# A change to a kernel

A Trainium2 kernel in Tile for eight cores. Each change is traced through the code before it is run; then its result is given, and at the end why.

## The reference

~~~python
import numpy as np
import jax
import jax.numpy as jnp
def _softmax(x, axis=-1):
    return jax.nn.softmax(x, axis=axis)
def _gelu(x):
    return jax.nn.gelu(x, approximate=True)
def _silu(x):
    return jax.nn.silu(x)
def _sigmoid(x):
    return jax.nn.sigmoid(x)
def _layernorm(x, axis=-1, eps=1e-05):
    m = jnp.mean(x, axis=axis, keepdims=True)
    v = jnp.var(x, axis=axis, keepdims=True)
    return (x - m) / jnp.sqrt(v + eps)
def _scatter_add(tgt, idx, src, axis=0):
    return tgt.at[idx].add(src)
def _segment_sum(src, seg, n):
    return jax.ops.segment_sum(src, seg, n)
kernel_name = 'mk_prb_d1_jaxref_r4_0041d0'
def setup_float32(seed: int=0):
    np.random.seed(seed)
    _w = jnp.asarray
    def _L0_attn_setup():
        import jax, jax.numpy as jnp
        import numpy as np
        D_MODEL = 256
        NUM_HEADS = 16
        HEAD_DIM = D_MODEL // NUM_HEADS
        key = jax.random.key(0)
        ks = jax.random.split(key, 5)
        B, S = (1, 1024)
        scale = 0.02
        return {'x': jax.random.normal(ks[0], (B, S, D_MODEL), dtype=jnp.float32), 'w_q': jax.random.normal(ks[1], (D_MODEL, D_MODEL), dtype=jnp.float32) * scale, 'w_k': jax.random.normal(ks[2], (D_MODEL, D_MODEL), dtype=jnp.float32) * scale, 'w_v': jax.random.normal(ks[3], (D_MODEL, D_MODEL), dtype=jnp.float32) * scale, 'w_o': jax.random.normal(ks[4], (D_MODEL, D_MODEL), dtype=jnp.float32) * scale}
    _L0_attn_in = _L0_attn_setup()
    def _L0_ffn_setup():
        import jax, jax.numpy as jnp
        import numpy as np
        BLOCK = 32
        BETA = 4.0
        RANGE_SCALE = 0.5
        FP4_MAX = 6.0
        TINY = 1e-30
        def _fp4_round(a):
            e = jnp.clip(jnp.floor(jnp.log2(jnp.maximum(a, TINY))), 0.0, 2.0)
            step = jnp.exp2(e - 1.0)
            return jnp.round(a / step) * step
        def mxfp4_pseudo_quant(x, delta, block_size=BLOCK, beta=BETA, range_scale=RANGE_SCALE):
            shp = x.shape
            xb = x.reshape(-1, block_size)
            amax = jnp.max(jnp.abs(xb), axis=-1, keepdims=True)
            e = jnp.floor(jnp.log2(jnp.maximum(amax, TINY)))
            scale = jnp.where(amax > 0, jnp.exp2(e - 2.0), 1.0)
            d = range_scale * jnp.tanh(beta * delta)
            scale = scale * jnp.exp2(d)
            xs = xb / scale
            q = jnp.sign(xs) * _fp4_round(jnp.clip(jnp.abs(xs), 0.0, FP4_MAX))
            y = scale * (xs + jax.lax.stop_gradient(q - xs))
            return y.reshape(shp)
        key = jax.random.key(0)
        ks = jax.random.split(key, 5)
        B, S, D_IN, D_OUT = (4, 2048, 256, 256)
        x = jax.random.normal(ks[0], (B, S, D_IN), dtype=jnp.float32)
        weight = jax.random.normal(ks[1], (D_OUT, D_IN), dtype=jnp.float32) * 0.02
        bias = jax.random.normal(ks[2], (D_OUT,), dtype=jnp.float32) * 0.02
        delta_w = jax.random.normal(ks[3], (D_OUT, D_IN // BLOCK), dtype=jnp.float32) * 0.01
        delta_act = jax.random.normal(ks[4], (1,), dtype=jnp.float32) * 0.01
        return {'x': x, 'weight': weight, 'bias': bias, 'delta_w': delta_w, 'delta_act': delta_act}
    _L0_ffn_in = _L0_ffn_setup()
    _d = {'L0_attn_x': _L0_attn_in['x'], 'L0_attn_w_q': _L0_attn_in['w_q'], 'L0_attn_w_k': _L0_attn_in['w_k'], 'L0_attn_w_v': _L0_attn_in['w_v'], 'L0_attn_w_o': _L0_attn_in['w_o'], 'L0_ffn_weight': _L0_ffn_in['weight'], 'L0_ffn_bias': _L0_ffn_in['bias'], 'L0_ffn_delta_w': _L0_ffn_in['delta_w'], 'L0_ffn_delta_act': _L0_ffn_in['delta_act']}
    _x0 = _d['L0_attn_x']
    _d['L0_attn_x'] = jax.random.normal(jax.random.fold_in(jax.random.key(0), 1), (4, 2048, 256), dtype=_x0.dtype)
    del _x0
    return _d
def reference_float32(L0_attn_x, L0_attn_w_q, L0_attn_w_k, L0_attn_w_v, L0_attn_w_o, L0_ffn_weight, L0_ffn_bias, L0_ffn_delta_w, L0_ffn_delta_act):
    def _L0_attn_ref(x, w_q, w_k, w_v, w_o):
        import jax, jax.numpy as jnp
        import numpy as np
        D_MODEL = 256
        NUM_HEADS = 16
        HEAD_DIM = D_MODEL // NUM_HEADS
        B, S, _ = x.shape
        q = x @ w_q.T
        k = x @ w_k.T
        v = x @ w_v.T
        q = q.reshape(B, S, NUM_HEADS, HEAD_DIM)
        k = k.reshape(B, S, NUM_HEADS, HEAD_DIM)
        v = v.reshape(B, S, NUM_HEADS, HEAD_DIM)
        scale = HEAD_DIM ** (-0.5)
        scores = jnp.einsum('bqhd,bkhd->bhqk', q, k) * scale
        weights = jax.nn.softmax(scores, axis=-1)
        out = jnp.einsum('bhqk,bkhd->bqhd', weights, v)
        concat = out.reshape(B, S, D_MODEL)
        return concat @ w_o.T
    def _L0_ffn_ref(x, weight, bias, delta_w, delta_act):
        import jax, jax.numpy as jnp
        import numpy as np
        BLOCK = 32
        BETA = 4.0
        RANGE_SCALE = 0.5
        FP4_MAX = 6.0
        TINY = 1e-30
        def _fp4_round(a):
            e = jnp.clip(jnp.floor(jnp.log2(jnp.maximum(a, TINY))), 0.0, 2.0)
            step = jnp.exp2(e - 1.0)
            return jnp.round(a / step) * step
        def mxfp4_pseudo_quant(x, delta, block_size=BLOCK, beta=BETA, range_scale=RANGE_SCALE):
            shp = x.shape
            xb = x.reshape(-1, block_size)
            amax = jnp.max(jnp.abs(xb), axis=-1, keepdims=True)
            e = jnp.floor(jnp.log2(jnp.maximum(amax, TINY)))
            scale = jnp.where(amax > 0, jnp.exp2(e - 2.0), 1.0)
            d = range_scale * jnp.tanh(beta * delta)
            scale = scale * jnp.exp2(d)
            xs = xb / scale
            q = jnp.sign(xs) * _fp4_round(jnp.clip(jnp.abs(xs), 0.0, FP4_MAX))
            y = scale * (xs + jax.lax.stop_gradient(q - xs))
            return y.reshape(shp)
        x_q = mxfp4_pseudo_quant(x, delta_act)
        w_q = mxfp4_pseudo_quant(weight, delta_w.reshape(-1, 1))
        return jnp.einsum('bsd,od->bso', x_q, w_q) + bias
    x = L0_attn_x
    xn = _layernorm(x, axis=-1)
    x = x + _L0_attn_ref(xn, L0_attn_w_q, L0_attn_w_k, L0_attn_w_v, L0_attn_w_o) + _L0_ffn_ref(xn, L0_ffn_weight, L0_ffn_bias, L0_ffn_delta_w, L0_ffn_delta_act)
    return x
_drawn_inputs = setup_float32
def setup_float32(seed=0):
    import zlib
    import numpy as np
    out = dict(_drawn_inputs(seed))
    spreads = {}
    factors = {'L0_attn_w_q': 8.0,
     'L0_attn_w_k': 8.0,
     'L0_attn_w_v': 8.0,
     'L0_attn_w_o': 8.0,
     'L0_ffn_bias': 12.967,
     'L0_ffn_delta_w': 31.44}
    for name, (base, spread) in spreads.items():
        noise = np.random.default_rng([zlib.crc32(name.encode()), seed]).standard_normal(out[name].shape)
        drawn = base * np.exp(spread * noise) if base else spread * noise
        out[name] = jnp.asarray(drawn.astype(out[name].dtype))
    for name, factor in factors.items():
        out[name] = (out[name] * factor).astype(out[name].dtype)
    return out
def setup_inputs():
    return {k: jnp.asarray(v).astype(jnp.bfloat16) for k, v in setup_float32(0).items()}
def reference(**inputs):
    out = reference_float32(**{k: v.astype(jnp.float32) for k, v in inputs.items()})
    return jax.tree.map(lambda v: v.astype(jnp.bfloat16), out)
~~~

## The kernel

This version passes the check below. Lines that stand in the diff are not repeated here, as marked.

~~~python
import math
import concourse.bass as bass
import concourse.tile as tile
from concourse import mybir
F32 = mybir.dt.float32
BF16 = mybir.dt.bfloat16
I16 = mybir.dt.int16
I32 = mybir.dt.int32
ALU = mybir.AluOpType
ACTF = mybir.ActivationFunctionType
AX = mybir.AxisListType
N_CORES = 8
# ... lines 13 to 27 stand in the diff
    nc = tc.nc
    out = outs[0]
    xf = ins["L0_attn_x"][:, :, :].flatten_outer_dims()
# ... lines 31 to 46 stand in the diff
    for g in range(4):
        base = own0 if g < 2 else oth0
        rows = xf[bass.ds(base + (g % 2) * 512, 512), :]
        nc.sync.dma_start(
            out=x_sb[:, g * 4 : g * 4 + 4, :],
            in_=rows.rearrange("(t p) d -> p t d", p=128),
        )
    wraw = {}
    for nm in ("w_k", "w_q", "w_v", "w_o"):
        t = cst.tile([128, 2, D], BF16, name=nm)
        nc.scalar.dma_start(out=t[:], in_=ins["L0_attn_" + nm][:, :].rearrange("(c p) i -> p c i", p=128))
        wraw[nm] = t
    nc.scalar.preload_act_table_set("natural_log_exp_and_others")
    wf_raw = cst.tile([128, 2, D], BF16, name="wf_raw")
    nc.sync.dma_start(out=wf_raw[:], in_=ins["L0_ffn_weight"][:, :].rearrange("(c p) i -> p c i", p=128))
    dw = cst.tile([128, 2, 8], BF16, name="dw")
    nc.sync.dma_start(out=dw[:], in_=ins["L0_ffn_delta_w"][:, :].rearrange("(c p) i -> p c i", p=128))
    bias_sb = cst.tile([1, D], BF16, name="bias_sb")
    nc.sync.dma_start(out=bias_sb[:], in_=ins["L0_ffn_bias"][:].rearrange("(a i) -> a i", a=1))
    da = cst.tile([128, 1], BF16, name="da")
    nc.sync.dma_start(out=da[:], in_=ins["L0_ffn_delta_act"][:].rearrange("(a i) -> a i", a=1).to_broadcast([128, 1]))
    ones_f = cst.tile([128, 128], F32, name="ones_f")
    nc.vector.memset(ones_f[:], 1.0)
    id_f = cst.tile([128, 128], F32, name="id_f")
    ident = cst.tile([128, 128], BF16, name="ident")
    for dst in (ident, id_f):
        nc.gpsimd.affine_select(out=dst[:], in_=ones_f[:], compare_op=ALU.is_equal, fill=0.0, base=0,
                                pattern=[[-1, 128]], channel_multiplier=1)
    eps_t = cst.tile([128, 1], F32, name="eps_t")
    nc.vector.memset(eps_t[:], 1e-5)
    tiny_t = cst.tile([128, 1], F32, name="tiny_t")
    nc.vector.memset(tiny_t[:], 1e-18)
    wqt = cst.tile([128, 2, HEADS, 32], BF16, name="wqt")
    wkt = cst.tile([128, 2, HEADS, 32], BF16, name="wkt")
    e_k = cst.tile([128, 1], F32, name="e_k")
# ... lines 82 to 96 stand in the diff
    xt = cst.tile([128, 2, 2048], BF16, name="xt")
    def bn(g):
        sts = []
        for t in range(4 * g, 4 * g + 4):
            sts.append(wrk.tile([128, 6], F32, tag="bn", name="st", bufs=8))
            nc.vector.bn_stats(sts[-1][:], x_sb[:, t, :])
        for t in range(4):
            nc.vector.bn_aggr(mv[:, 4 * g + t, :], sts[t][:])
    xns = {}
    def normalize(g):
        sl = slice(4 * g, 4 * g + 4)
        lnv = wrk.tile([128, 4], F32, tag="lnv", name="lnv")
        nc.scalar.activation(lnv[:], mv[:, sl, 1], ACTF.Ln, bias=eps_t[:])
        nc.scalar.activation(rstd[:, sl], lnv[:], ACTF.Exp, scale=-0.5)
        nc.vector.scalar_tensor_tensor(nbias[:, sl], mv[:, sl, 0], -1.0, rstd[:, sl], op0=ALU.mult, op1=ALU.mult)
        xns[g] = wrk.tile([128, 4, D], BF16, tag="xn", name="xn_bf", bufs=2)
        for t in range(4 * g, 4 * g + 4):
            eng = nc.vector if t % 4 < 3 else nc.gpsimd
            eng.tensor_scalar(xns[g][:, t - 4 * g, :], x_sb[:, t, :], rstd[:, t : t + 1], nbias[:, t : t + 1],
                              op0=ALU.mult, op1=ALU.add)
    def transpose_x(g):
        tp = misc_ps([128, 2, 512], BF16)
        for i in range(4):
            for fc in range(2):
                nc.tensor.transpose(tp[:, fc, i * 128 : (i + 1) * 128],
                                    xns[g][:, i, fc * 128 : (fc + 1) * 128], ident[:])
        nc.scalar.copy(xt[:, :, g * 512 : (g + 1) * 512], tp[:])
    def transpose_w(src):
        tp = misc_ps([128, 2, D], BF16)
        for fc in range(2):
            for c in range(2):
                nc.tensor.transpose(tp[:, fc, c * 128 : (c + 1) * 128], src[:, c, fc * 128 : (fc + 1) * 128], ident[:])
        return tp
    def simple_t(nm):
        t = cst.tile([128, 2, D], BF16, name=nm + "t")
        nc.scalar.copy(t[:], transpose_w(wraw[nm])[:])
        return t
    def pad_heads(dst, src):
        for fc in range(2):
            nc.gpsimd.tensor_copy(dst[:, fc, :, 0:16], src[:, fc, :].rearrange("p (h d) -> p h d", h=HEADS))
    k2 = cst.tile([128, 16, HEADS], F32, name="k2")
    q2 = cst.tile([128, 8, HEADS], F32, name="q2")
    def norms2(wt, t2, dst):
        ps = misc_ps([128, 2, D])
        for i in range(2):
            t = 2 * t2 + i
            for fc in range(2):
                nc.tensor.matmul(ps[:, i, :], lhsT=xt[:, fc, t * 128 : (t + 1) * 128], rhs=wt[:, fc, :],
                                 start=fc == 0, stop=fc == 1)
        sq = wrk.tile([128, 2, D], F32, tag="sq", name="sq", bufs=4)
        nc.scalar.activation(sq[:], ps[:], ACTF.Square)
        return lambda: nc.vector.tensor_reduce(dst, sq[:].rearrange("p t (h d) -> p t h d", h=HEADS), axis=AX.X,
                                               op=ALU.add)
    def norms_k(t2):
        return norms2(wkf, t2, k2[:, 2 * t2 : 2 * t2 + 2, :])
    def norms_q(t2):
        return norms2(wqf, t2, q2[:, 2 * t2 : 2 * t2 + 2, :])
    lnk = cst.tile([128, HEADS], F32, name="lnk")
    lnq = cst.tile([128, 8, HEADS], F32, name="lnq")
    def shifts():
        kmx = cst.tile([128, HEADS], F32, name="kmx")
        nc.vector.tensor_reduce(kmx[:], k2[:].rearrange("p t h -> p h t"), axis=AX.X, op=ALU.max)
        tp = misc_ps([16, 128])
        yield
        nc.tensor.transpose(tp[:], kmx[:], id_f[:])
        km1 = cst.tile([16, 1], F32, name="km1")
        nc.vector.tensor_reduce(km1[:], tp[:], axis=AX.X, op=ALU.max)
        kd = cst.tile([16, 16], F32, name="kd")
        nc.vector.tensor_scalar_mul(kd[:], id_f[0:16, 0:16], km1[:])
        kb = misc_ps([128, 16])
        nc.tensor.matmul(kb[:], lhsT=ones_f[0:16, :], rhs=kd[:], start=True, stop=True)
        yield
        nc.scalar.activation(lnk[:], kb[:], ACTF.Ln, bias=tiny_t[:])
# ... lines 170 to 237 stand in the diff
    bn(0)
    wkf = simple_t("w_k")
    wqf = simple_t("w_q")
    pad_heads(wkt, wkf)
    pad_heads(wqt, wqf)
    normalize(0)
    bn(1)
    wvt = simple_t("w_v")
    transpose_x(0)
    normalize(1)
    reds = [norms_k(0), norms_q(0), norms_k(1), norms_q(1)]
    bn(2)
    transpose_x(1)
    for f in reds:
        f()
    normalize(2)
    reds = [norms_k(2), norms_q(2), norms_k(3), norms_q(3)]
    bn(3)
    transpose_x(2)
    proj_v(0, "act")
    proj_v(1, "act")
    for f in reds:
        f()
    normalize(3)
    reds = [norms_k(4), norms_k(5)]
    proj_v(2, "act")
    proj_v(3, "act")
    transpose_x(3)
    for f in reds:
        f()
    nc.scalar.activation(lnq[:], q2[:], ACTF.Ln, bias=tiny_t[:])
    nc.vector.tensor_reduce(e_k[:], id_f[:, 16:128:32], axis=AX.X, op=ALU.add)
    for f in [norms_k(6), norms_k(7)]:
# ... lines 271 to 294 stand in the diff
        mgf = wrk.tile([128, n], F32, tag="mgf", name="mgf", bufs=1)
        nc.vector.tensor_scalar(mgf[:], mg[:].bitcast(F32), 1.0, 1.5 * 2.0**22, op0=ALU.max, op1=ALU.mult)
        nc.gpsimd.tensor_add(xs, xs, mgf[:])
        nc.gpsimd.tensor_sub(dst_q, xs, mgf[:])
        yield
        yield
    def block_scale(src3, nb, scale_out, inv_out, fac):
        am = wrk.tile([128, nb], F32, tag="am", name="am")
        nc.vector.tensor_reduce(am[:], src3, axis=AX.X, op=ALU.max, apply_absolute_value=True)
        nc.vector.tensor_scalar_max(am[:], am[:], 1e-30)
        ei = wrk.tile([128, nb], I32, tag="ei", name="ei")
        nc.vector.tensor_single_scalar(ei[:], am[:].bitcast(I32), 0x7F800000, op=ALU.bitwise_and)
        nc.vector.tensor_scalar_mul(scale_out, ei[:].bitcast(F32), 0.25)
        sf = wrk.tile([128, nb], F32, tag="sf", name="sf")
        if fac is None:
            nc.vector.tensor_copy(sf[:], scale_out)
        elif fac.shape[-1] == 1:
            nc.vector.tensor_scalar_mul(sf[:], scale_out, fac)
        else:
            nc.vector.tensor_mul(sf[:], scale_out, fac)
        nc.vector.reciprocal(inv_out, sf[:])
        return sf
    def exp2_tanh(dst, src, n):
        a = wrk.tile([128, n], F32, tag="et", name="et")
        nc.scalar.activation(a[:], src, ACTF.Exp, scale=8.0)
        nc.vector.tensor_scalar_add(a[:], a[:], 1.0)
        nc.vector.reciprocal(a[:], a[:])
        nc.vector.tensor_scalar(a[:], a[:], -LN2, 0.5 * LN2, op0=ALU.mult, op1=ALU.add)
        nc.scalar.activation(dst, a[:], ACTF.Exp)
    fac_a = cst.tile([128, 1], F32, name="fac_a")
    exp2_tanh(fac_a[:], da[:], 1)
    fac_w = cst.tile([128, 16], F32, name="fac_w")
    exp2_tanh(fac_w[:], dw[:].rearrange("p c b -> p (c b)"), 16)
    wfq = cst.tile([128, 2, D], BF16, name="wfq")
    wft = cst.tile([128, 2, D], BF16, name="wft")
    def ffn_weight():
        n = 2 * D
        w32 = wrk.tile([128, n], F32, tag="xs", name="w32", bufs=2)
        src3 = wf_raw[:].rearrange("p c (b k) -> p (c b) k", k=32)
        sc = wrk.tile([128, 16], F32, tag="sc", name="sc")
        inv = wrk.tile([128, 16], F32, tag="inv", name="inv")
        sf = block_scale(src3, 16, sc[:], inv[:], fac_w[:])
        nc.vector.tensor_scalar_mul(sf[:], sf[:], fac_a[:])
        w3 = w32[:].rearrange("p (b k) -> p b k", k=32)
        nc.gpsimd.tensor_mul(w3, src3, inv[:].unsqueeze(2).to_broadcast([128, 16, 32]))
        yield
        yield
        yield
        nc.vector.tensor_scalar(w32[:], w32[:], 6.0, -6.0, op0=ALU.min, op1=ALU.max)
        q = wrk.tile([128, n], F32, tag="q", name="q", bufs=2)
        yield from fp4_quant(w32[:], q[:], n)
        nc.gpsimd.tensor_mul(wfq[:].rearrange("p c (b k) -> p (c b) k", k=32), q[:].rearrange("p (b k) -> p b k", k=32),
                             sf[:].unsqueeze(2).to_broadcast([128, 16, 32]))
        yield
        yield
        yield True
        nc.vector.tensor_copy(wft[:], transpose_w(wfq)[:])
        yield
    xq_t = cst.tile([128, 2, OWN], BF16, name="xq_t")
    def ffn_act(t2):
        n = 2 * D
        xs = wrk.tile([128, n], F32, tag="xs", name="xs", bufs=2)
        for i in range(2):
            t = 2 * t2 + i
            nc.gpsimd.tensor_scalar(xs[:, i * D : (i + 1) * D], x_sb[:, t, :], rstd[:, t : t + 1], nbias[:, t : t + 1],
                                    op0=ALU.mult, op1=ALU.add)
        yield
        x3 = xs[:].rearrange("p (b k) -> p b k", k=32)
        sc = wrk.tile([128, 16], F32, tag="sc", name="sc")
        inv = wrk.tile([128, 16], F32, tag="inv", name="inv")
        block_scale(x3, 16, sc[:], inv[:], fac_a[:])
        nc.gpsimd.tensor_mul(x3, x3, inv[:].unsqueeze(2).to_broadcast([128, 16, 32]))
        yield
        yield
        yield
        nc.vector.tensor_scalar(xs[:], xs[:], 6.0, -6.0, op0=ALU.min, op1=ALU.max)
        q = wrk.tile([128, n], F32, tag="q", name="q", bufs=2)
        yield from fp4_quant(xs[:], q[:], n)
        xq = wrk.tile([128, n], BF16, tag="xq", name="xq", bufs=2)
        nc.gpsimd.tensor_mul(xq[:].rearrange("p (b k) -> p b k", k=32), q[:].rearrange("p (b k) -> p b k", k=32),
                             sc[:].unsqueeze(2).to_broadcast([128, 16, 32]))
        yield
        yield True
        tp = misc_ps([128, 2, D], BF16)
        for fc in range(2):
            for i in range(2):
                nc.tensor.transpose(tp[:, fc, i * 128 : (i + 1) * 128],
# ... lines 382 to 488 stand in the diff
    def out_tile(qb, c):
        tp = misc_ps([128, 2, 128], BF16)
        for fc in range(2):
            nc.tensor.transpose(tp[:, fc, :], attn[qb][:, c, fc * 128 : (fc + 1) * 128], ident[:])
        at = wrk.tile([128, 2, 128], BF16, tag="at", name="at")
        nc.vector.tensor_copy(at[:], tp[:])
        yield
        tok = slice((qb * 4 + c) * 128, (qb * 4 + c + 1) * 128)
        ps = misc_ps([128, D])
        for fc in range(2):
            nc.tensor.matmul(ps[:], lhsT=xq_t[:, fc, tok], rhs=wft[:, fc, :], start=fc == 0, stop=False)
        nc.tensor.matmul(ps[:], lhsT=ones512[:], rhs=bias_sb[:], start=False, stop=False)
        for fc in range(2):
            nc.tensor.matmul(ps[:], lhsT=at[:, fc, :], rhs=wot[:, fc, :], start=False, stop=fc == 1)
        nc.vector.tensor_add(mine[qb][:, c, :], ps[:], x_sb[:, qb * 4 + c, :])
        yield
    def send(qb):
        with tc.collective(replica_groups=[list(range(N_CORES))], shared_outs=[every[qb][:]], sems=1) as cc:
            (recv,) = cc.sems
            inc = cc.remote_dma_broadcast_einops(
                every[qb][:].rearrange("p r c d -> p r (c d)"), mine[qb][:].rearrange("p c d -> p (c d)"),
                remote_sem=recv, repeat="R p f -> S p R f")
            cc.wait_inc(recv, inc, acquire=[every[qb][:]])
        for r in range(N_CORES):
            nc.sync.dma_start(out=out_v[qb][:, r, :, :], in_=every[qb][:, r, :, :])
# ... lines 514 to 526 stand in the diff
        for c in range(4):
            for _ in out_tile(0, c):
                yield True
        send(0)
        while True:
            yield
    side = side_work()
# ... lines 534 to 540 stand in the diff
            if g + 1 < ng:
# ... lines 542 to 574 stand in the diff
                pass
    region.__exit__(None, None, None)
    send(1)
    for pl in pools:
        pl.release()
~~~

## The check

Each version is built for the chip and then run in the instruction-level simulator with its race detector on. The run must end, and the outputs must be finite and agree with the reference within bounds. A version can fail by a data race, a semaphore race, a deadlock, NaN or inf, wrong values, a read of memory that it has not written, or a refusal by the build. The simulator fills memory that was never written with NaN and refuses most reads of bytes that still belong to an earlier tile. Tile gives a tile its slot at its first write; tiles of one tag take their slots in the order in which the code first writes them, while other ready work may be reordered; a deadlock over slots is found when the kernel is built. The race detector takes semaphore waits and drains, with what follows from them, as order. Queue order serves between TensorE's matmuls and transposes, except in the row-tile case below; on another engine it does not order a compute instruction's write after an earlier compute instruction's read, whatever the distance. It also counts as data races, when nothing orders them, two engines on one PSUM bank and 32-partition quadrant, reads included; two matmuls from different row tiles of one tiling mode into one bank and quadrant; and two Pool instructions in which different Q7 cores both read or both write the same 16 partitions, the cores being counted from each operand's start partition. A wait on an engine's compute instruction covers its earlier compute instructions. Most reads of SBUF or PSUM bytes last written under another tensor's name are refused, padding included.

## Change 1, to the kernel above

~~~diff
--- before.py
+++ after.py
@@ -13,15 +13,15 @@
 HEADS, HD, D = 16, 16, 256
 OWN = 1024
 NKT = 16
-NPAIR = 8
+NHG = 4
 LN2 = math.log(2.0)
 QSCALE = 0.25 * 128.0 / LN2
 EXP_SCALE = LN2 / 128.0
 MARGIN = 70.0
 SHIFTS = (0, 43, 85)
 Y_BIAS = 16045.7606
-D_HALVES = (((0, 0),), ((1, 1),), ((0, 0),), ((1, 0), (1, 1)), ((0, 1),), ((1, 0),), ((0, 1),), ((1, 0), (1, 1)))
-D_LIST = [(2 * i + c, j) for i, g in enumerate(D_HALVES) for c, j in g]
+SKIPS = (5, 10, 15)
+SKIP_BLOCKS = (0, 1, 2, 4, 5)
 def input_shard_spec():
     return {"L0_attn_x": (("core_a", "core_b"), None, None)}
 def kernel(tc, ins, outs):
@@ -31,16 +31,14 @@
     pid = nc.sync.partition_id()
     cst = tc.alloc_tile_pool(name="cst", bufs=1)
     wrk = tc.alloc_tile_pool(name="wrk", bufs=3)
-    pp = tc.alloc_tile_pool(name="pp", bufs=20)
+    pp = tc.alloc_tile_pool(name="pp", bufs=8)
     pd = tc.alloc_tile_pool(name="pd", bufs=4)
-    ps_a = tc.alloc_tile_pool(name="ps_a", bufs=5, space=bass.MemoryType.PSUM)
-    ps_d = tc.alloc_tile_pool(name="ps_d", bufs=2, space=bass.MemoryType.PSUM)
-    ps_o = tc.alloc_tile_pool(name="ps_o", bufs=1, space=bass.MemoryType.PSUM)
-    pools = [ps_o, ps_d, ps_a, pd, pp, wrk, cst]
+    pools = [pd, pp, wrk, cst]
+    ps = {"early": tc.alloc_tile_pool(name="ps_early", bufs=8, space=bass.MemoryType.PSUM)}
     def misc_ps(shape, dtype=F32):
-        return ps_d.tile(shape, dtype, tag="d", name="misc")
-    def big_ps(shape):
-        return ps_a.tile(shape, F32, tag="a", name="big")
+        if "early" in ps:
+            return ps["early"].tile(shape, dtype, tag="m", name="misc")
+        return ps["d"].tile(shape, dtype, tag="d", name="misc")
     x_sb = cst.tile([128, 16, D], BF16, name="x_sb")
     own0 = nc.sync.snap((pid % 2) * OWN)
     oth0 = nc.sync.snap(OWN - (pid % 2) * OWN)
@@ -82,15 +80,11 @@
     ones512 = cst.tile([1, 128], BF16, name="ones512")
     v_sb = cst.tile([128, NKT, HEADS, 32], BF16, name="v_sb")
     cpl = cst.tile([128, 8, HEADS, 32], BF16, name="cpl")
-    sel = cst.tile([128, 2, 17], BF16, name="sel")
     nc.vector.memset(cpl[:], 0.0)
     nc.gpsimd.memset(wkt[:], 0.0)
     nc.gpsimd.memset(wqt[:], 0.0)
     nc.gpsimd.memset(ones512[:], 1.0)
     nc.gpsimd.memset(v_sb[:, :, :, 16:32], 1.0)
-    for j in range(2):
-        nc.gpsimd.tensor_add(sel[:, j, :], ident[:, 32 * j : 32 * j + 17],
-                             ident[:, 64 + 32 * j : 64 + 32 * j + 17])
     mv = cst.tile([128, 16, 2], F32, name="mv")
     rstd = cst.tile([128, 16], F32, name="rstd")
     nbias = cst.tile([128, 16], F32, name="nbias")
@@ -170,68 +164,49 @@
         nc.vector.tensor_add(lnq[:], lnq[:], lnk[:].unsqueeze(1).to_broadcast([128, 8, HEADS]))
         nc.scalar.activation(lnq[:], lnq[:], ACTF.Exp, scale=0.5)
         nc.vector.tensor_scalar(cpl[:, :, :, 16], lnq[:], -1.0, 4.0 * MARGIN, op0=ALU.mult, op1=ALU.add)
-    qts, kts = [], []
-    for p in range(NPAIR):
-        qts.append(cst.tile([128, OWN], BF16, name=f"qt{p}"))
-        kts.append(cst.tile([128, OWN], BF16, name=f"kt{p}"))
-    xt_kt = xt[:].rearrange("p f (a b t) -> p f a b t", b=2, t=128)
-    def proj_k_mm(ps, p, m):
-        for fc in range(2):
-            for c in range(2):
-                nc.tensor.matmul(ps[64 * c : 64 * c + 64, :],
-                                 lhsT=wkt[:, fc, 2 * p : 2 * p + 2, :].rearrange("p h d -> p (h d)"),
-                                 rhs=xt_kt[:, fc, 4 * m : 4 * m + 4, c, :], start=fc == 0, stop=fc == 1)
-    def proj_k_copy(eng, dst, src):
+    qts = [cst.tile([128, OWN], BF16, name=f"qt{h}") for h in range(NHG)]
+    kts = [cst.tile([128, 2 * OWN], BF16, name=f"kt{h}") for h in range(NHG)]
+    def four(w, i, hg):
+        return w[:, i, 4 * hg : 4 * hg + 4, :].rearrange("p h d -> p (h d)")
+    def proj_k(hg, m, eng):
+        pt = misc_ps([128, 512])
+        sl = slice(m * 512, (m + 1) * 512)
+        for fc in range(2):
+            nc.tensor.matmul(pt[:], lhsT=four(wkt, fc, hg), rhs=xt[:, fc, sl], start=fc == 0, stop=fc == 1)
         if eng == "act":
-            nc.scalar.activation(dst, src, ACTF.Identity, bias=e_k[:])
+            nc.scalar.activation(kts[hg][:, sl], pt[:], ACTF.Identity, bias=e_k[:])
         else:
-            nc.vector.tensor_scalar_add(dst, src, e_k[:])
-    def proj_k_half(p, m, eng="dve", early=False):
-        ps = big_ps([128, 512]) if early else misc_ps([128, 512])
-        proj_k_mm(ps, p, m)
-        proj_k_copy(eng, kts[p][:, m * 512 : (m + 1) * 512], ps[:])
-    def proj_q(p, qb, eng):
-        ps = misc_ps([128, 512])
-        for fc in range(2):
-            for c in range(2):
-                o = ps[64 * c : 64 * c + 64, :]
-                nc.tensor.matmul(o, lhsT=wqt[:, fc, 2 * p : 2 * p + 2, :].rearrange("p h d -> p (h d)"),
-                                 rhs=xt[:, fc, qb * 512 : (qb + 1) * 512], start=fc == 0, stop=fc == 1)
-            if fc == 1:
-                continue
-            for t in range(4):
-                for c in range(2):
-                    o = ps[64 * c : 64 * c + 64, :]
-                    nc.tensor.matmul(o[:, t * 128 : (t + 1) * 128],
-                                     lhsT=cpl[:, qb * 4 + t, 2 * p : 2 * p + 2, :].rearrange("p h d -> p (h d)"),
-                                     rhs=ident[:], start=False, stop=False)
-            if fc == 0:
-                yield
-        dst = qts[p][:, qb * 512 : (qb + 1) * 512]
+            nc.vector.tensor_scalar_add(kts[hg][:, sl], pt[:], e_k[:])
+    def proj_q(hg, qb, eng):
+        pt = misc_ps([128, 512])
+        sl = slice(qb * 512, (qb + 1) * 512)
+        nc.tensor.matmul(pt[:], lhsT=four(wqt, 0, hg), rhs=xt[:, 0, sl], start=True, stop=False)
+        for t in range(4):
+            nc.tensor.matmul(pt[:, t * 128 : (t + 1) * 128], lhsT=four(cpl, qb * 4 + t, hg), rhs=ident[:],
+                             start=False, stop=False)
+        nc.tensor.matmul(pt[:], lhsT=four(wqt, 1, hg), rhs=xt[:, 1, sl], start=False, stop=True)
         if eng == "act":
-            nc.scalar.mul(dst, ps[:], QSCALE)
+            nc.scalar.mul(qts[hg][:, sl], pt[:], QSCALE)
         else:
-            nc.vector.tensor_scalar_mul(dst, ps[:], QSCALE)
-        yield
+            nc.vector.tensor_scalar_mul(qts[hg][:, sl], pt[:], QSCALE)
     def proj_v(k2, eng):
-        ps = big_ps([128, 2, D])
+        pt = misc_ps([128, 2, D])
         for i in range(2):
             kt = 2 * k2 + i
             for fc in range(2):
-                nc.tensor.matmul(ps[:, i, :], lhsT=xt[:, fc, kt * 128 : (kt + 1) * 128], rhs=wvt[:, fc, :],
+                nc.tensor.matmul(pt[:, i, :], lhsT=xt[:, fc, kt * 128 : (kt + 1) * 128], rhs=wvt[:, fc, :],
                                  start=fc == 0, stop=fc == 1)
-        src = ps[:].rearrange("p k (h d) -> p (k h) d", h=HEADS)
+        src = pt[:].rearrange("p k (h d) -> p (k h) d", h=HEADS)
         dst = v_sb[:, 2 * k2 : 2 * k2 + 2, :, 0:16].rearrange("p k h d -> p (k h) d")
         if eng == "act":
             nc.scalar.copy(dst, src)
         else:
             nc.vector.tensor_copy(dst, src)
-    v_x = cst.tile([128, len(D_LIST), 2, NPAIR, 32], BF16, name="v_x")
-    def scaled_v(i):
-        kt, j = D_LIST[i]
+    v_x = cst.tile([128, NKT, 2, NHG, 32], BF16, name="v_x")
+    def scaled_v(kt):
         for z in range(2):
-            nc.gpsimd.tensor_scalar(v_x[:, i, z, :, :], v_sb[:, kt, j : HEADS : 2, :], 2.0 ** (-SHIFTS[z + 1] / 128.0), 0.0,
-                                    op0=ALU.mult, op1=ALU.add)
+            nc.gpsimd.tensor_scalar(v_x[:, kt, z, :, :], v_sb[:, kt, kt % 4 : HEADS : 4, :],
+                                    2.0 ** (-SHIFTS[z + 1] / 128.0), 0.0, op0=ALU.mult, op1=ALU.add)
     E = mybir.EngineType
     region = tc.manual_schedule(engines={E.PE, E.Activation, E.DVE})
     region.__enter__()
@@ -271,24 +246,28 @@
         f()
     sh = shifts()
     next(sh)
-    proj_k_half(0, 0, "act", True)
-    proj_k_half(0, 1, "act", True)
+    wot = simple_t("w_o")
+    for m in range(4):
+        proj_k(0, m, "act")
     next(sh)
     proj_v(4, "dve")
+    for m in range(2):
+        proj_k(1, m, "act")
     for _ in sh:
         pass
-    for _ in proj_q(0, 0, "dve"):
-        pass
+    proj_q(0, 0, "dve")
     proj_v(5, "act")
-    proj_k_half(1, 0, "dve", True)
-    proj_v(6, "act")
-    proj_k_half(1, 1, "act", True)
-    proj_v(7, "dve")
-    proj_k_half(2, 0, "act", True)
-    proj_k_half(2, 1, "dve", True)
-    for i in range(len(D_LIST)):
-        scaled_v(i)
-    wot = simple_t("w_o")
+    proj_v(6, "dve")
+    proj_v(7, "act")
+    for m in range(2, 4):
+        proj_k(1, m, "act")
+    proj_q(1, 0, "dve")
+    for h in (2, 3):
+        for m in range(4):
+            proj_k(h, m, "act" if m % 2 else "dve")
+        proj_q(h, 0, "act" if h == 2 else "dve")
+    for kt in range(NKT):
+        scaled_v(kt)
     def fp4_quant(xs, dst_q, n):
         mg = wrk.tile([128, n], I32, tag="mg", name="mg", bufs=1)
         nc.vector.tensor_single_scalar(mg[:], xs.bitcast(I32), 0x7F800000, op=ALU.bitwise_and)
@@ -382,107 +361,111 @@
                                     xq[:, i * D + fc * 128 : i * D + (fc + 1) * 128], ident[:])
         nc.vector.tensor_copy(xq_t[:, :, t2 * D : (t2 + 1) * D], tp[:])
         yield
-    recips = cst.tile([128, 16, 4, 2], F32, name="recips")
-    lsum = cst.tile([128, 16, 4, 2], F32, name="lsum")
+    ps.pop("early").release()
+    ps["a"] = tc.alloc_tile_pool(name="ps_a", bufs=2, space=bass.MemoryType.PSUM)
+    ps["d"] = tc.alloc_tile_pool(name="ps_d", bufs=1, space=bass.MemoryType.PSUM)
+    ps["o"] = tc.alloc_tile_pool(name="ps_o", bufs=1, space=bass.MemoryType.PSUM)
+    pools[:0] = [ps["o"], ps["d"], ps["a"]]
+    recips = cst.tile([128, 8, 4, 4], F32, name="recips")
+    lsum = cst.tile([128, 8, 4, 4], F32, name="lsum")
     attn = [cst.tile([128, 4, D], BF16, name=f"attn{qb}") for qb in range(2)]
-    def qk(ps_ap, qb, p, kt, j):
-        c, i = kt % 2, kt // 2
-        r = slice(64 * c + 32 * j, 64 * c + 32 * j + 32)
-        nc.tensor.matmul(ps_ap, lhsT=kts[p][r, i * 128 : (i + 1) * 128],
-                         rhs=qts[p][r, qb * 512 : (qb + 1) * 512], start=True, stop=True)
-    groups = [(b, i) for b in range(16) for i in range(NKT // 2)]
+    groups = []
+    for b in range(2 * NHG):
+        skips = SKIPS if b in SKIP_BLOCKS else ()
+        for kt in range(NKT):
+            groups.append((b, [(kt, h) for h in range(4) if h != kt % 4], None if kt in skips else kt,
+                           kt == NKT - 1 and not skips))
+        if skips:
+            groups.append((b, [(kt, kt % 4) for kt in skips], None, True))
     a_ps, d_ps = {}, {}
     o_tiles = {}
     pv_queue = []
-    pv_state = {"blk": 0, "done": [0, 0]}
-    PV_TOTAL = [sum(3 if (kt, j) in D_LIST else 1 for kt in range(NKT)) for j in range(2)]
-    d_state = {"n": 0}
+    pv_state = {"blk": 0, "done": 0}
+    d_state = {"y": None, "kts": []}
+    def qk(ps_ap, b, kt, h):
+        qb, hg = b // NHG, b % NHG
+        r = slice(32 * h, 32 * h + 32)
+        nc.tensor.matmul(ps_ap, lhsT=kts[hg][r, kt * 128 : (kt + 1) * 128],
+                         rhs=qts[hg][r, qb * 512 : (qb + 1) * 512], start=True, stop=True)
     def emit_qk(g):
-        b, i = groups[g]
-        qb, p = b // NPAIR, b % NPAIR
-        halves = [(2 * i + c, j) for c in range(2) for j in range(2)]
-        a_ps[g], d_ps[g] = [], []
-        for h in [h for h in halves if h not in D_LIST]:
-            t = ps_a.tile([128, 512], F32, tag="a", name="s_a")
-            qk(t[:], qb, p, *h)
-            a_ps[g].append((h, t))
-        for h in [h for h in halves if h in D_LIST]:
-            t = ps_d.tile([128, 512], F32, tag="d", name="s_d")
-            qk(t[:], qb, p, *h)
-            d_ps[g].append((h, t))
+        b, ah, dk, _ = groups[g]
+        t = ps["a"].tile([128, 3, 512], F32, tag="a", name="s_a")
+        a_ps[g] = t
+        for i, (kt, h) in enumerate(ah):
+            qk(t[:, i, :], b, kt, h)
+        if dk is not None:
+            t = ps["d"].tile([128, 512], F32, tag="d", name="s_d")
+            d_ps[g] = t
+            qk(t[:], b, dk, dk % 4)
+    def flush_d(g, b):
+        y, ks = d_state["y"], d_state["kts"]
+        if not ks:
+            return
+        hg, n = b % NHG, len(ks)
+        nc.vector.tensor_single_scalar(y[1][:, 0:n, :], y[0][:, 0:n, :], SHIFTS[1], op=ALU.add)
+        nc.gpsimd.tensor_scalar(y[2][:, 0:n, :], y[0][:, 0:n, :], 1.0, float(SHIFTS[2]), op0=ALU.mult, op1=ALU.add)
+        for z, lag in enumerate((1, 2, 3)):
+            for k, kt in enumerate(ks):
+                v = v_sb[:, kt, 4 * hg + kt % 4, :] if z == 0 else v_x[:, kt, z - 1, hg, :]
+                pv_queue.append((g + lag, b, kt % 4, v, y[z][:, k, :].bitcast(BF16)))
+        d_state["kts"] = []
     def emit_exp(g):
-        b, i = groups[g]
-        p = b % NPAIR
-        for (kt, j), t in a_ps.pop(g):
-            pt = pp.tile([128, 512], BF16, tag="p", name="pt")
-            nc.scalar.activation(pt[:], t[:], ACTF.Exp, scale=EXP_SCALE)
-            pv_queue.append((g + 1, b, j, v_sb[:, kt, 2 * p + j, :], pt[:]))
-        for h, t in d_ps.pop(g):
-            n = d_state["n"]
-            d_state["n"] += 1
-            if n % 2 == 0:
+        b, ah, dk, last = groups[g]
+        hg = b % NHG
+        pt = pp.tile([128, 3, 512], BF16, tag="p", name="pt")
+        nc.scalar.activation(pt[:], a_ps.pop(g)[:], ACTF.Exp, scale=EXP_SCALE)
+        for i, (kt, h) in enumerate(ah):
+            pv_queue.append((g + 1, b, h, v_sb[:, kt, 4 * hg + h, :], pt[:, i, :]))
+        if dk is not None:
+            if not d_state["kts"]:
                 d_state["y"] = [pd.tile([128, 2, 512], I16, tag=f"y{z}", name=f"y{z}") for z in range(3)]
-                d_state["h"] = []
-            y = d_state["y"]
-            d_state["h"].append(h)
-            nc.vector.tensor_scalar(y[0][:, n % 2, :], t[:], Y_BIAS, 0.0, op0=ALU.add, op1=ALU.max)
-            if n % 2 == 1:
-                nc.vector.tensor_single_scalar(y[1][:], y[0][:], SHIFTS[1], op=ALU.add)
-                nc.gpsimd.tensor_scalar(y[2][:], y[0][:], 1.0, float(SHIFTS[2]), op0=ALU.mult, op1=ALU.add)
-                for z, lag in enumerate((1, 2, 3)):
-                    for k, (kt, j) in enumerate(d_state["h"]):
-                        v = v_sb[:, kt, 2 * p + j, :] if z == 0 else v_x[:, D_LIST.index((kt, j)), z - 1, p, :]
-                        pv_queue.append((g + lag, b, j, v, y[z][:, k, :].bitcast(BF16)))
-    def emit_pv(g):
-        blk = pv_state["blk"]
-        done = pv_state["done"]
-        ready = [[x for x in pv_queue if x[0] <= g and x[1] == blk and x[2] == j] for j in range(2)]
-        take = []
-        for j in range(2):
-            n = len(ready[j])
-            if done[j] + n < PV_TOTAL[j]:
-                n = n // 2 * 2
-            take.append(n)
-        finishing = all(done[j] + take[j] == PV_TOTAL[j] for j in range(2))
+            n = len(d_state["kts"])
+            d_state["kts"].append(dk)
+            nc.vector.tensor_scalar(d_state["y"][0][:, n, :], d_ps.pop(g)[:], Y_BIAS, 0.0, op0=ALU.add, op1=ALU.max)
+        if len(d_state["kts"]) == 2 or last:
+            flush_d(g, b)
+    def pv_total(b, h):
+        skipped = sum(kt % 4 == h for kt in SKIPS) if b in SKIP_BLOCKS else 0
+        return NKT + 2 * (NKT // 4 - skipped)
+    def emit_pv(g, limit):
+        b = pv_state["blk"]
+        if b not in o_tiles:
+            o_tiles[b] = [ps["o"].tile([128, 512], F32, tag="o", name="o_acc"), [0] * 4]
+        o, done = o_tiles[b]
+        ready = [[x for x in pv_queue if x[0] <= g and x[1] == b and x[2] == h] for h in range(4)]
+        left = [pv_total(b, h) - done[h] for h in range(4)]
+        finishing = all(len(ready[h]) == left[h] for h in range(4))
+        n = max(left) if finishing else min(limit, min(len(r) for r in ready))
         if not finishing:
-            n = min(take[0], take[1], 4)
-            take = [min(n, PV_TOTAL[j] - 2 - done[j]) // 2 * 2 for j in range(2)]
-        if take[0] + take[1] == 0:
-            return False
-        if blk not in o_tiles:
-            o_tiles[blk] = ps_o.tile([128, 512], F32, tag="o", name="o_acc")
-        o = o_tiles[blk]
-        for k in range(max(take)):
-            for j in range(2):
-                if k >= take[j]:
+            n = min([n] + [x - 1 for x in left])
+        for k in range(n):
+            for h in range(4):
+                if k >= len(ready[h]):
                     continue
-                x = ready[j][k]
+                x = ready[h][k]
                 pv_queue.remove(x)
-                c = done[j] % 2
-                r = slice(32 * (2 * c + j), 32 * (2 * c + j) + 32)
-                nc.tensor.matmul(o[r, :], lhsT=x[3], rhs=x[4], start=done[j] < 2, stop=done[j] >= PV_TOTAL[j] - 2)
-                done[j] += 1
+                done[h] += 1
+                nc.tensor.matmul(o[32 * h : 32 * h + 32, :], lhsT=x[3], rhs=x[4], start=done[h] == 1,
+                                 stop=done[h] == pv_total(b, h))
         if not finishing:
             return False
-        pv_state["blk"], pv_state["done"] = blk + 1, [0, 0]
+        pv_state["blk"] = b + 1
         return True
-    def norm_copy(qb, p):
-        o = o_tiles.pop(qb * NPAIR + p)
+    def norm_copy(b):
         osb = wrk.tile([128, 512], BF16, tag="osb", name="osb", bufs=2)
-        nc.vector.tensor_copy(osb[:], o[:])
+        nc.vector.tensor_copy(osb[:], o_tiles[b][0][:])
         return osb
-    def norm_rest(qb, p, osb):
-        nt = misc_ps([128, 4, 2, 17])
+    def norm_rest(b, osb):
+        qb, hg = b // NHG, b % NHG
+        nt = o_tiles.pop(b)[0][:, 0:272].rearrange("p (c h d) -> p c h d", c=4, h=4)
+        pick = ident[:].rearrange("p (h d) -> p h d", h=4)[:, :, 0:17]
         for c in range(4):
-            nc.tensor.matmul(nt[:, c, :, :].rearrange("p a b -> p (a b)"), lhsT=osb[:, c * 128 : (c + 1) * 128],
-                             rhs=sel[:].rearrange("p a b -> p (a b)"), start=True, stop=True)
-        rc = recips[:, qb * 8 + p, :, :]
-        ls = lsum[:, qb * 8 + p, :, :]
-        nc.vector.tensor_scalar_max(ls, nt[:, :, :, 16], 1e-36)
-        nc.vector.reciprocal(rc, ls)
+            nc.tensor.matmul(nt[:, c, :, :], lhsT=osb[:, c * 128 : (c + 1) * 128], rhs=pick, start=True, stop=True)
+        nc.vector.tensor_scalar_max(lsum[:, b, :, :], nt[:, :, :, 16], 1e-36)
+        nc.vector.reciprocal(recips[:, b, :, :], lsum[:, b, :, :])
         nc.vector.tensor_mul(
-            attn[qb][:, :, 2 * p * HD : (2 * p + 2) * HD].rearrange("p c (a b) -> p c a b", a=2),
-            nt[:, :, :, 0:16], rc.unsqueeze(3).to_broadcast([128, 4, 2, 16]))
+            attn[qb][:, :, 4 * hg * HD : (4 * hg + 4) * HD].rearrange("p c (a b) -> p c a b", a=4),
+            nt[:, :, :, 0:16], recips[:, b, :, :].unsqueeze(3).to_broadcast([128, 4, 4, 16]))
     every = [cst.tile([128, N_CORES, 4, D], BF16, name="every")] * 2
     mine = [cst.tile([128, 4, D], BF16, name=f"mine{qb}") for qb in range(2)]
     out_v = out[:, :, :].flatten_outer_dims().rearrange("(r q c p) d -> q p r c d", r=N_CORES, q=2, c=4, p=128)
@@ -514,13 +497,17 @@
     norm_done = [False]
     def side_work():
         yield True
-        for p in range(3, NPAIR):
-            for m in range(2):
-                proj_k_half(p, m)
-                yield (p, m) != (NPAIR - 1, 1)
+        proj_q(0, 1, "dve")
+        yield True
+        proj_q(1, 1, "dve")
+        yield
         yield from ffn_weight()
         for t2 in range(4):
             yield from ffn_act(t2)
+            if t2 in (0, 2):
+                yield True
+                proj_q(2 + t2 // 2, 1, "dve")
+                yield
         while not norm_done[0]:
             yield
         yield True
@@ -534,7 +521,6 @@
     ng = len(groups)
     if True:
         emit_qk(0)
-        proj = None
         finished = None
         takes_bank = next(side)
         for g in range(ng + 8):
@@ -542,33 +528,19 @@
                 emit_qk(g + 1)
             if g < ng:
                 emit_exp(g)
-            free = g + 1 >= ng or len(d_ps[g + 1]) < 2
-            copied = False
-            if finished is not None and finished[1] is None:
-                b = finished[0]
-                finished = (b, norm_copy(b // NPAIR, b % NPAIR))
-                copied = True
-            elif finished is not None and free and proj is None:
-                b, osb = finished
-                norm_rest(b // NPAIR, b % NPAIR, osb)
-                norm_done[0] = b >= NPAIR - 1
-                finished = None
-                free = False
-            if finished is None or finished[1] is not None:
-                if emit_pv(g):
-                    assert finished is None
-                    finished = (pv_state["blk"] - 1, None)
-            if g >= ng:
-                continue
-            b, i = groups[g]
-            if i == 0 and b < 15:
-                proj = proj_q((b + 1) % NPAIR, (b + 1) // NPAIR, "dve")
-            if proj is not None and free:
-                if next(proj, "end") == "end":
-                    proj = None
-                free = False
-            if (free or not takes_bank) and not copied:
+            if finished is not None:
+                if finished[1] is None:
+                    finished[1] = norm_copy(finished[0])
+                else:
+                    norm_rest(*finished)
+                    norm_done[0] = finished[0] >= NHG - 1
+                    finished = None
+            elif pv_state["blk"] < 2 * NHG and emit_pv(g, 3):
+                finished = [pv_state["blk"] - 1, None]
+            bank = g + 1 >= ng or groups[g + 1][2] is None
+            if g < ng and (bank or not takes_bank):
                 takes_bank = next(side)
+        assert not pv_queue and finished is None
         assert not pv_queue and finished is None
         for c in range(4):
             for _ in out_tile(1, c):
~~~

### Trace

1. The diff, hunk by hunk.
   - Constants: `NHG = 4`, `SKIPS = (5, 10, 15)`, `SKIP_BLOCKS = (0, 1, 2, 4, 5)` replace `D_LIST`.
   - Pools: `pp` has 8 buffers. PSUM is first `ps_early` (8 banks), later `a` 2x3, `d` 1, `o` 1.
   - `sel` goes.
   - Projections: four heads per `qts`/`kts` tile, `kts` [128, 2048], `v_x` [128, 16, 2, 4, 32].
   - Early phase: new order, and `wot` made earlier.
   - Main functions: groups of three heads on ScalarE plus one on VectorE; `emit_pv` takes up to 3 per head; `norm_rest` reuses the `o` tile.
   - `side_work` and the main loop: `proj_q` for qb 1 moves into side work; a bank step runs only when `g + 1 >= ng` or `groups[g + 1][2] is None`.

2. PSUM and SBUF space. Tags `a`, `d`, `o` take 6 + 1 + 1 = 8 banks, after `early` is released. SBUF per partition: `qts` 16 to 8 KiB, `kts` 16 to 16 KiB, `v_x` 10 to 8 KiB, `pp` 20 x 1 KiB to 8 x 3 KiB. The sum falls, so space closes.

3. Head layout. `four(w, i, hg)` gives 4 x 32 = 128 columns, so head h sits on partitions 32h to 32h+31. `e_k` reduces `id_f[:, 16:128:32]`, which is 1 at partitions 16, 48, 80 and 112, the shift row of each head. `cpl[..., 16]` lands on the same rows through `ident`. `v_sb[:, kt, kt % 4 : HEADS : 4, :]` indexes hg exactly as `v_x[:, kt, z - 1, hg, :]` reads it. The layout is right.

4. Do row tiles share a bank? Group kt=0 writes h=1,2,3 into `t[:, 0..2, :]`, three banks, and h=0 into `d`. The extra group holds (5,1), (10,2), (15,3), again three banks. A slot is rewritten by group g+2 only after the `Exp` of g has read it, and that waited for the earlier matmuls. The one `ACTF.Exp` read over three banks is legal; the Trainium skill's advanced-details page allows one instruction to read several PSUM banks. Closed.

5. PV accumulation. `done[h]` is raised first, so `start=done[h] == 1` marks the first matmul. The outputs at `32 * h` are separate quadrants, and the PSUM page of the Trainium skill makes the `first_mm` clear per bank and quadrant, so four open groups are independent. Block 0: head 0 has 12 + 12 = 24 items; head 1 has 12 + 1 + 9 = 22, equal to `pv_total` = 16 + 2*(4-1). Counts agree.

6. Can `pp` with 8 slots deadlock? `pt(g)` needs the matmuls of `pt(g-8)` emitted by trip g. Block 0 flushes kt 14 at group 16, so its last item is ready at trip 19. `norm_copy` follows at 20, `norm_rest` at 21, and block 1's first `emit_pv` at 22. Tiles 17 to 22 are then held: six. Trip 22 takes all of tiles 17 and 18, trip 23 finishes 19 and 20. In the middle of block 0, trip 11, head 1 limits `done` to 11 and head 0 still owes group 7, consumed by trip 14, before the limit of 15. No cycle.

7. The single `d` bank. `emit_qk(g + 1)` writes `s_d` before `emit_exp(g)` reads the earlier one, but PE simply waits for a VectorE read that does not depend on it. A misc tile placed while `s_d(g+1)` is unread would close a cycle: its VectorE copy stands before the read that frees the bank. `bank = g + 1 >= ng or groups[g + 1][2] is None` prevents that, if each yielded flag describes the next step. `yield True` stands before every `proj_q`, `transpose_w(wfq)`, `tp` and `out_tile` half, so this deadlock closes.

8. `norm_rest` writes columns 0:272 of the `o` tile after `norm_copy` has read it, since `osb` is the stationary operand. Each matmul there is a whole group, so clearing bits does no harm. `pick` chooses rows 32h to 32h+16, matching `nt[:, :, :, 16]` as denominator. Closed.

9. Does the side work finish within the loop? Bank trips exist only in skip blocks, at in-block indices 4, 9, 14, 15. Blocks start at 0, 17, 34, 51, 67, 84, 101, 117, and ng = 5*17 + 3*16 = 133. Bank trips are 4, 9, 14, 15; 21, 26, 31, 32; 38, 43, 48, 49; 71, 76, 81, 82; 88, 93, 98, 99; and 132. Blocks 3, 6 and 7 have none, except the last trip, through `g + 1 >= ng`.

10. Side steps by trip, one `next(side)` each.
   - 4: `proj_q(0,1)`. 9: `proj_q(1,1)`. 10 to 17: `ffn_weight` up to its `yield True`, so 14 and 15 pass on plain steps. 21: the transpose to `wft`.
   - 22 to 29: `ffn_act(0)` up to `yield True`. 31: its transpose. 32 only reaches the `yield True` in `side_work`. 38: `proj_q(2,1)`.
   - 39 to 46: `ffn_act(1)`. 48: its transpose. 49 to 56: `ffn_act(2)`; it then waits for a bank until 71.
   - 72: flag. 76: `proj_q(3,1)`. 77 to 84: `ffn_act(3)`. 88: its transpose. 89: `norm_done[0]` is already True (block 3 ends near trip 71), so `yield True`.
   - 93: `out_tile(0,0)` first half. 98: second half. 99: `out_tile(0,1)` first half. 132: its second half.

   Both late `proj_q` steps precede blocks 6 and 7, so `qts` is written in time.

11. What remains after trip 132? `out_tile(0,2)`, `out_tile(0,3)` and `send(0)` need four more halves and one more resume. Is there a drain? The loop runs to ng + 8, but `if g < ng and (bank or not takes_bank)` stops side work at 132. After it stand only the asserts, `out_tile(1, c)`, `region.__exit__`, `send(1)` and the release of the pools. The printed hunks cover the loop's tail, and `next(side)` appears nowhere later.

12. Could the total have been off by a few trips? Eighteen bank resumes are needed, counting the one that reaches `send(0)`. The 21 available lose 14, 15, 26, 32, 43, 49, 81 and 82 to plain steps, leaving 13. Five are missing, more than a miscount of one yield would recover. `fp4_quant` shows exactly two yields.

13. Consequence. `send(0)` is the only writer of `out_v[0]`; `send(1)` writes `out_v[1]`. Half the tokens of `out` are never written on any core. Nothing in the kernel reads them, so no read is refused; the output holds the simulator's NaN fill. The asserts pass: block 7 finishes PV at trip 135, its copy is at 136 and its `norm_rest` at 137, below 141.

14. Forecast. Slots, banks and layouts close, and no race was found. The side generator is abandoned before `send(0)` on every schedule, since this is decided while the code is traced. Unwritten output, appearing as NaN, is expected to be the first failure; finite wrong values would need the output memory to start filled.

Verdict before the run: it produces NaN or inf (chance of passing: 4 in 100).

### Result

The version gave wrong values.

~~~text
AssertionError: relative error 7.084248e-01 > 2e-2
assert 0.7084248188060397 < 0.02
~~~

## Trying a fix

Step 11 found it: `send(0)` is never traced, so `out_v[0]`, half the tokens, stays unwritten. 0.7084 is close to the square root of one half, as zeros there would give; step 13's NaN does not appear. A finite generator, drained after the loop, supplies the missing halves.

~~~diff
--- before.py
+++ after.py
@@ -516,6 +516,4 @@
                 yield True
         send(0)
-        while True:
-            yield
     side = side_work()
     ng = len(groups)
@@ -540,5 +538,7 @@
             bank = g + 1 >= ng or groups[g + 1][2] is None
             if g < ng and (bank or not takes_bank):
-                takes_bank = next(side)
+                takes_bank = next(side, False)
+        for _ in side:
+            pass
         assert not pv_queue and finished is None
         assert not pv_queue and finished is None
~~~

The drain follows every `emit_qk` and `norm_rest`, so the `d` bank is free, `norm_done[0]` is True and `attn[0]` is complete. It places the last halves and `send(0)` whatever the exact trip count. No tile is added. The remaining risks are `send(0)` coming close before `send(1)` on the shared `every`, and a numerical fault hidden behind the missing half; the projections, counts and head indices recounted show none. Chance of passing: 85 in 100.

The patched version passed the check.

The pass bears out the missing drain, though not the exact shortfall, since the drain works for any count. It cures the fault and adds no wait of its own. It does not restore the overlap that the code intended: five steps of side work, `send(0)` among them, are now placed behind the attention loop, just before `out_tile(1, c)`. The two edits were tested only together, and the patched version was not run on a chip.

## Why change 1 failed

The rule comes from the code: a generator's stores exist only if something resumes it far enough, and here the loop alone did so, under `if g < ng and (bank or not takes_bank)`.

Before the change there was no drain either. Supply protected these lines: `ps_d` had two buffers, and `free` began as `g + 1 >= ng or len(d_ps[g + 1]) < 2`, which six of the eight entries of `D_HALVES` allow, over 128 groups. `norm_rest` and `proj` took some of those trips, and the rest sufficed.

A chip would be harmed too: no instruction stores those rows. What its memory would hold is not run.

The trace in hindsight. Steps 9 to 12 reached the cause, and a recount confirms 21, 18, 8 and 13. Step 13 went wrong: "the output holds the simulator's NaN fill". It applied the stated NaN fill to the output tensor without asking whether that fill covers what the check reads back. The reported error is finite, so the fill did not appear there; that the rows read as zeros is inferred from the size of the error, as the message names no rows. The NaN expected in step 14 and in the verdict rests on the same assumption.

The printed code could settle that half the rows were missing. Step 14 named finite wrong values as the alternative if the output memory started filled, and the error of an all-zero half could have been worked out beforehand.

To carry over. When work hidden in a generator is advanced only on certain loop trips, and a change alters the trips or the steps, count the gated steps against the trips up to the last store, less those lost to plain steps, or see that something after the loop drains the rest. An assert there would report a shortfall but not supply it.
